# A change to a kernel

A Trainium2 kernel in raw Bass. Each change is traced through the code before it is run; then its result is given, and at the end why.

## The inputs

The reference program's inputs, by name, type and shape:

~~~text
x: float32 [8, 256, 1024]
ctx_4096: float32 [8, 256, 1024]
L0_attn_q_weight: float32 [1024, 1024]
L0_attn_q_scale: float32 [1024]
L0_attn_k_weight: float32 [256, 1024]
L0_attn_k_scale: float32 [256]
L0_attn_v_weight: float32 [256, 1024]
L0_attn_v_scale: float32 [256]
L0_attn_o_weight: float32 [1024, 1024]
L0_attn_o_scale: float32 [1024]
L0_xattn_Wq_d: float32 [1024, 128]
L0_xattn_W_qk: float32 [128, 1024]
L0_xattn_Wkv_d: float32 [1024, 64]
L0_xattn_Wv_u: float32 [64, 1024]
L0_ffn_U1: float32 [1024, 256]
L0_ffn_V1: float32 [256, 5504]
L0_ffn_U2: float32 [2752, 256]
L0_ffn_V2: float32 [256, 1024]
L0_ffn_b1: float32 [5504]
L0_ffn_b2: float32 [1024]
~~~

## The kernel

This version passes the check below. Parts that the changes do not touch are left out, as marked.

~~~python
from contextlib import ExitStack
import concourse.bass as bass
from concourse import mybir
F32 = mybir.dt.float32
F32R = mybir.dt.float32r
F16 = mybir.dt.float16
ALU = mybir.AluOpType
ACT = mybir.ActivationFunctionType
AX = mybir.AxisListType
BATCH, SEQ, D = 8, 256, 1024
P = 128
TOK = BATCH * SEQ
KB = D // P
GT = 512
NG = TOK // GT
TILES = GT // P
GB = GT // SEQ
QT = SEQ // P
HEADS, KV_HEADS = 32, 8
HD = D // HEADS
REP = HEADS // KV_HEADS
KVD = KV_HEADS * HD
KT = KVD // P
UH = GB * REP
HP = REP // 2
SUB = 3 * HD
XH, XD = 16, 64
XPAIRS = XH // 2
LQ = 128
XUH = GB * 2
INTER, RANK = 2752, 256
RB = RANK // P
FB = (INTER + P - 1) // P
FLAST = INTER - (FB - 1) * P
CB = 4
CHUNKS = (FB + CB - 1) // CB
LN_EPS = 1e-5
SIGN_EPS = 1e-8
PASSES = ((0, 0), (0, 1), (1, 0))
AHEAD = 3
LEAD = 2 * UH
Q_STACKS = 4
GROUP_HEADS = KV_HEADS * UH
SELF_UNITS = NG * KV_HEADS
SELF_HEADS = SELF_UNITS * UH
ON_SCALAR = (1, 3, 5, 7)
PT_RING, FOLD_RING = 8, 4
QB, VB, OB = KB, KB + KT, KB + 2 * KT
NSC = OB + KB
def attention_order(first, heads, side, lead):
    order = []
# ... lines 52 to 98 left out
    order = [("ones",), ("scales",), row(0), ("wload", QB), row(1), row(2), row(3), ("scales_out",)]
# ... lines 100 to 113 left out
        def put(i, *piece, side=side):
            side.setdefault(i, []).extend(piece)
# ... lines 116 to 223 left out
def z_turn(g, i):
    return [("turn", "z", g, i // 2, i % 2), ("split", "z", g, i // 2, i % 2)]
# ... lines 226 to 231 left out
    order = [("xg_load", 0, j) for j in range(XPAIRS)]
# ... lines 233 to 261 left out
                side.setdefault(10 + 2 * i, []).append(z_turn(0, i))
            for i, at in enumerate((5, 15)):
                side.setdefault(at, []).append([("u1_load", i)])
                side.setdefault(at + 6, []).append([("u1_split", i)])
                side.setdefault(at + 10, []).append([("u1_rest", i)])
        body, late = attention_order(g * XPAIRS * XUH, XPAIRS * XUH, side, lead)
        order += body
    return order + late
def ffn_order():
    order = [("u2_zero",), ("iw_load", 0), ("b1_load",), ("iw_load", 1)]
    down = lambda g, i: [("down", g, i // 2, i % 2)] + ([("down_out", g, i // 2)] if i % 2 else [])
    for i in range(2 * RB):
        order += down(0, i)
        if i == 1:
            order += [("b2_load",), ("iw", 0, 0)]
    order += [("iw", 0, 1), ("b1",), ("b1_out",)]
    for g in range(NG):
        plan = {f: [] for f in range(FB)}
        if g:
            for i in range(2 * TILES):
                plan[i + 1].append([("y", g - 1, i), ("y_out", g - 1, i)])
                if i in (1, 3):
                    plan[i + 2].append([("y_load", g - 1, i // 2 + 2)])
        if g + 1 < NG:
            for i, f in enumerate((5, 6, 7, 11)):
                plan[f].append([("load", "z", g + 1, i)])
                plan[f + 1].append([("norm", "z", g + 1, i)])
            for i in range(2 * TILES):
                plan[i + 9].append(z_turn(g + 1, i))
            for i in range(2 * RB):
                plan[i + 17].append(down(g + 1, i))
        if g == 0:
            for c in range(2, CHUNKS):
                plan[CB * (c - 2)].insert(0, [("iw_load", c)])
            for i in range(RB):
                plan[3 + CB * i].append([("v2_load", i)])
        plan[FB - 2].append([("y_load", g, 0)])
        plan[FB - 1].append([("y_load", g, 1)])
        if g == NG - 1:
            plan[FB - 1] += [[("y_load", g, 2)], [("y_load", g, 3)]]
        for f in range(FB):
            order.append(("dw", g, f))
            if f + 2 < FB:
                order.append(("iw", g, f + 2))
            elif g + 1 < NG:
                order.append(("iw", g + 1, f + 2 - FB))
            order.append(("gu", g, f))
            order += [piece[0] for piece in plan[f]]
            if f:
                order.append(("z", g, f - 1))
            for piece in plan[f]:
                order += piece[1:]
        order += [("z", g, FB - 1), ("z_out", g)]
    for i in range(2 * TILES):
        order += [("y", NG - 1, i), ("y_out", NG - 1, i)]
    return order
ORDER = self_order() + [("phase", 2)] + cross_order() + [("phase", 3)] + ffn_order()
BANKED = {"scales": "scales_out", "sturn": "sevac", "turn": "split", "row_v": "row_v_out", "row_o": "row_o_out",
          "k": "k_out", "v": "v_out", "q": "q_out", "top": "top_out", "o": "o_out", "lowq": "lowq_out",
          "lowkv": "lowkv_out", "xq": "xq_out", "vup": "vup_out", "xfin": "xfin_out", "b1": "b1_out",
          "down": "down_out", "y": "y_out"}
CHUNKED = ("q", "o", "down", "lowkv")
# ... lines 324 to 332 left out
        elif step[0] in back:
# ... lines 334 to 338 left out
def ordinals(*kinds):
    return {step: i for i, step in enumerate(s for s in ORDER if s[0] in kinds)}
def row_buffers():
    out, before, last, count = {}, {}, {}, {"xin": 0, "xres": 0}
# ... lines 343 to 348 left out
        elif step[0] in ("o_load", "v2_load") or step in (("u1_load", 0), ("raw_load", 1)):
# ... lines 350 to 358 left out
        before[step] = last.get((ring, b))
        last[ring, b] = step
    return out, before
BANK_USE, LENT = bank_uses()
ROWS, ROWS_BEFORE = row_buffers()
SPLIT = ordinals("split")
NORM = ordinals("norm")
BN_OF = {}
# ... lines 367 to 369 left out
ON_VECTOR = [("y", 0, m) for m in range(TILES)]
POOL_NORM = {s: i for i, s in enumerate(s for s in NORM if s[1:] not in ON_VECTOR)}
SIGN = ordinals("sign")
EVAC_SIGN = ordinals("sevac")
STACK = ordinals("k_out", "q_out")
XSTACK = ordinals("xq_out")
STORES = {}
# ... lines 377 to 382 left out
    def __init__(self, eng):
        self.eng, self.met = eng, {}
    def wait_ge(self, sem, value):
        if self.met.get(id(sem), 0) < value:
            self.eng.wait_ge(sem, value)
            self.met[id(sem)] = value
def as_f32(a):
    return a.bitcast(F32) if a.dtype == F32R else a
def build_program(nc, x, ctx_in, wq, qs, wk, ks, wv, vs, wo, os_, wq_d, w_qk, wkv_d, wv_u,
                  u1, v1, u2, v2, b1, b2, out):
    ctx = ExitStack()
    def sb(name, shape, dt, where=ctx):
        return where.enter_context(nc.sbuf_tensor(name, shape, dt))
    def semaphore(name):
        return ctx.enter_context(nc.semaphore(name))
    x1 = nc.dram_tensor("x1_scratch", [TOK, D], F32, kind="Internal").ap()
    x2 = nc.dram_tensor("x2_scratch", [TOK, D], F32, kind="Internal").ap()
# ... lines 400 to 428 left out
    OT = [sb("attnT_hi", [P, KB, GT], F16, mem), sb("attnT_lo", [P, KB, GT], F16, mem)]
# ... lines 430 to 441 left out
    PT = wide[0:PT_RING]
    prob, probT = wide[0:3], wide[3:9]
    mem = ExitStack()
    hi_lo = lambda name, shape: [sb(f"{name}_{n}", shape, F32R, mem) for n in ("hi", "lo")]
# ... lines 446 to 463 left out
    u2_all = sb("u2_all", [P, FB, RANK], F32, mem)
    zT = [sb(f"zT_{n}", [P, RB, GT], F32R, mem) for n in ("hi", "lo")]
    hT3 = [sb(f"hT3_{n}", [P, KB, GT], F32R, mem) for n in ("hi", "lo")]
    u1s = [sb(f"u1_{n}", [P, KB, RANK], F32R, mem) for n in ("hi", "lo")]
    v2s = [sb(f"v2_{n}", [P, RB, D], F32R, mem) for n in ("hi", "lo")]
    v1_all = sb("v1_all", [P, RB, 2, INTER], F32, mem)
    v1s = [[sb(f"v1_{n}{i}", [P, 2, RB, P], F32R, mem) for n in ("hi", "lo")] for i in range(3)]
    u2s = [[sb(f"u2_{n}{i}", [P, RB, P], F32R, mem) for n in ("hi", "lo")] for i in range(3)]
    pT = [[sb(f"pT{i}_{n}", [P, RB, GT], F32R, mem) for n in ("hi", "lo")] for i in range(2)]
    inner = [sb(f"inner{i}", [P, GT], F32, mem) for i in range(2)]
    inner_hl = [sb(f"inner_hl{i}", [P, 2, GT], F32R, mem) for i in range(2)]
    b1c = sb("b1_cols", [P, 2 * FB], F32, mem)
    b2_all = sb("b2_all", [P, D], F32, mem)
    mem.close()
    b1_rows = inner[1]
    bank = [ctx.enter_context(nc.psum_tensor(f"bank{i}", [P, GT], F32)) for i in range(8)]
    tops, tiles, mixed, summed = bank[0:2], bank[2:4], bank[4], bank[5]
    scores, turned, attn, proj = bank[0:3], bank[3:5], bank[5], bank[6:8] + bank[4:6]
    z_banks = bank[4:6]
    names = ("consts scale_landed scale_mixed scale_cols abs chan mean_dve sign sign_set diag row_set "
             "row_copied ln_stat ln_pow ln_done y_applied split_hi split_lo stack_hi stack_lo v_set "
             "v_norm ones_set pre_scored pre_maxed top_hi top_lo tiled tile_exped folded mixed mix_copied summed sum_turned "
             "recip recip_set attn_out attn_hi attn_lo o_dve scored maxed exped flipped valued "
             "raw_vu raw_hi raw_lo cq_hi cq_lo ckv_hi ckv_lo xstack_hi xstack_lo "
             "xv_dve xv_act xrecip xcopied xnormed xadded "
             "u2_zero b1_zero b1_landed b1_set b2_landed u1_hi u1_lo p_hi p_lo v2_hi v2_lo "
             "iw_zero iw_hi iw_lo dw_hi dw_lo gate_up silu inner inner_hi inner_lo z_done z_hi z_lo y_dve").split()
    sem = {n: semaphore(n) for n in names}
    proj_full = [semaphore(f"proj{i}_full") for i in range(4)]
    evacuated = [semaphore(f"turned{i}_evacuated") for i in range(2)]
    landed = {"xin": [semaphore(f"xin{i}_landed") for i in range(3)],
              "xres": [semaphore(f"x_res{i}_landed") for i in range(2)]}
    stored = [semaphore(f"x_res{i}_stored") for i in range(2)]
    top_stacked = [semaphore(f"top_rows{i}_stacked") for i in range(2)]
    stacked = [semaphore(f"hi_lo{i}_stacked") for i in range(2)]
    xstacked = [semaphore(f"xhi_lo{i}_stacked") for i in range(2)]
    xg_landed = [semaphore(f"x_group{j}_landed") for j in range(XPAIRS)]
    x2_stored = [semaphore(f"x2_stored{j}") for j in range(XPAIRS)]
    iw_landed = [semaphore(f"inner_weights{c}_landed") for c in range(CHUNKS)]
    last_stored = [semaphore(f"last_out_stored{m}") for m in range(TILES)]
    def bank_of(*out_step):
        b, use, _ = BANK_USE[out_step]
        return proj[b], proj_full[b], use
# ... lines 507 to 513 left out
        if kind in ("row_v_out", "row_o_out"):
            return sem["row_copied"], 1 if kind == "row_v_out" else at[0] + 2
        if kind in ("k_out", "q_out"):
# ... lines 517 to 534 left out
            return sem["b1_set"], 1
        if kind == "down_out":
            return sem["p_lo"], RB * at[0] + at[1] + 1
        return sem["y_dve"], 2 * (at[0] * 2 * TILES + at[1]) + 2
    def bank_free(e, *out_step):
        giver = BANK_USE[out_step][2]
        if giver:
            e.wait_ge(*copied_out(*giver))
    def row_of(*load_step):
        ring, b, use = ROWS[load_step]
        return row_tile[ring][b], landed[ring][b], 16 * (use + 1)
# ... lines 546 to 552 left out
            return sem["u1_lo"], load[1] + 1
# ... lines 554 to 556 left out
            return sem["v2_lo"], load[1] + 1
        return stored[ROWS[load][1]], 16 * STORES[load]
    def normed(step):
        if step[1:] in ON_VECTOR:
            return sem["y_applied"], step[3] + 1
        return sem["ln_done"], POOL_NORM[step] + 1
    def self_rows_used(e):
        _, full, use = bank_of("q_out", NG - 1, KV_HEADS - 1)
        e.wait_ge(full, use + 1)
    def query_stacks_used(e):
        uses = NG * (KT + KB) // 2
        for b in range(2):
            e.wait_ge(stacked[b], 48 * uses)
        e.wait_ge(sem["tiled"], SELF_HEADS - UH)
    def x1_ready(e, g):
        for m in range(TILES):
            e.wait_ge(*released(("o_load", g, m)))
    def turned_into(ph):
        return hT if ph == "x" else hT3 if ph == "z" else actT[ph]
    def group_turned(e, ph, g):
        e.wait_ge(sem["split_lo"], max(SPLIT["split", ph, g, m, 1] for m in range(TILES)) + 1)
    def rows_low(e):
        for kind in ("lowq_out", "lowkv_out"):
            _, full, use = bank_of(kind, NG - 1)
            e.wait_ge(full, use + 1)
    def turned_free(e, ph, g):
        if ph == "z" and g == 0:
            rows_low(e)
        if ph == "c" and g == 0:
            self_rows_used(e)
        if ph == "y" and g == 0:
            query_stacks_used(e)
        if g:
            last_use = {"x": ("q_out", g - 1, KV_HEADS - 1), "y": ("lowq_out", g - 1), "c": ("lowkv_out", g - 1),
                        "z": ("down_out", g - 1, RB - 1)}[ph]
            _, full, use = bank_of(*last_use)
            e.wait_ge(full, use + 1)
    def x_sums_of(n):
        b, r = divmod(n % XUH, 2)
        return [row_sums[n // XUH % 3][:, b * QT + a, r:r + 1] for a in range(QT)]
    def head_of(n):
        U, i = divmod(n, UH)
        return (*divmod(U, KV_HEADS), *divmod(i, REP))
    def weight_rows(idx):
        if idx < VB:
            tile = rows(wq, idx) if idx < QB else rows(wk, idx - QB)
            return tile.rearrange("(i d) n -> d i n", d=HD)
        if idx < OB:
            return rows(wv, idx - VB)
        return rows(wo, idx - OB)
    def sign_home(idx):
        return sWo[:, :, (idx - OB) * P:(idx - OB + 1) * P] if idx >= OB else sW[:, :, idx * P:(idx + 1) * P]
    def inner_gu(f, n):
        return v1_all[:, :, :, f * P:f * P + n].rearrange("p r s n -> p s r n")
    RAW_SPLIT = {1: 2, 0: 3, 2: 4, 3: 5}
    ROW_FIRST = {"v": (VB, KT), "o": (OB, KB)}
    row_numbers = {("v", 0): 0, ("o", 0): 1, ("o", 1): 2}
    diag_first = {("v", 0): 0, ("o", 0): KT, ("o", 1): KT + 4}
    def tensor_program(e):
        pe = e.eng
        for kind, *at in ORDER:
            if kind == "scales":
                J, full, use = bank_of("scales_out")
                e.wait_ge(sem["consts"], 3)
# ... lines 621 to 695 left out
            elif kind == "pre":
                n = at[0]
                g, tq, b, r = head_of(n)
                U = n // UH
# ... lines 700 to 709 left out
            elif kind == "top":
                U = at[0]
# ... lines 712 to 759 left out
            elif kind == "score":
                n = at[0]
                U = n // XUH
                g, j = divmod(U, XPAIRS)
                b, r = divmod(n % XUH, 2)
                S = scores[n % 3]
# ... lines 766 to 866 left out
            elif kind == "xfin":
                U = at[0]
# ... lines 869 to 874 left out
            elif kind == "b1":
                J, full, use = bank_of("b1_out")
                e.wait_ge(sem["b1_landed"], 64)
                bank_free(e, "b1_out")
                pe.transpose(J[:, 0:2 * FB], b1_rows[0:2 * FB, 0:P], ident[0:2 * FB, 0:2 * FB]).then_inc(full, 1)
            elif kind == "down":
                g, r, c = at
                J, full, use = bank_of("down_out", g, r)
                if c == 0:
                    group_turned(e, "z", g)
                    e.wait_ge(sem["u1_lo"], 2)
                    bank_free(e, "down_out", g, r)
                for kb in range(4 * c, 4 * c + 4):
                    for wp, ap in PASSES:
                        t = pe.matmul(J[:, :], u1s[wp][:, kb, r * P:(r + 1) * P], hT3[ap][:, kb, :],
                                      start=kb == 0 and (wp, ap) == (0, 0), stop=kb == KB - 1 and wp == 1)
                if c == 1:
                    t.then_inc(full, 1)
            elif kind == "gu":
                g, f = at
                W = g * FB + f
                e.wait_ge(sem["iw_lo"], W + 1)
                e.wait_ge(sem["p_lo"], RB * (g + 1))
                for s in range(2):
                    G = bank[(2 * W + s) % 4]
                    if W > 1:
                        e.wait_ge(sem["silu"] if s == 0 else sem["inner"], W - 1)
                    for r in range(RB):
                        for wp, ap in PASSES:
                            t = pe.matmul(G[:, :], v1s[W % 3][wp][:, s, r, :], pT[g % 2][ap][:, r, :],
                                          start=r == 0 and (wp, ap) == (0, 0), stop=r == RB - 1 and wp == 1)
                    t.then_inc(sem["gate_up"], 1)
            elif kind == "z":
                g, f = at
                W = g * FB + f
                e.wait_ge(sem["inner_lo"], W + 1)
                e.wait_ge(sem["dw_lo"], W + 1)
                if f == 0 and g:
                    e.wait_ge(sem["z_lo"], RB * g)
                for r in range(RB):
                    for wp, ap in PASSES:
                        t = pe.matmul(z_banks[r][:, :], u2s[W % 3][wp][:, r, :], inner_hl[W % 2][:, ap, :],
                                      start=f == 0 and (wp, ap) == (0, 0), stop=f == FB - 1 and wp == 1,
                                      skip_group_check=True)
                t.then_inc(sem["z_done"], 1)
            elif kind == "y":
                g, i = at
                m, n = divmod(i, 2)
                J, full, use = bank_of("y_out", g, i)
                e.wait_ge(sem["z_lo"], RB * (g + 1))
                e.wait_ge(sem["v2_lo"], RB)
                bank_free(e, "y_out", g, i)
                for r in range(RB):
# ... lines 928 to 931 left out
    def scalar_program(e):
        act = e.eng
        for kind, *at in ORDER:
            if kind == "abs":
# ... lines 936 to 939 left out
                if k > 1:
                    before = [s for s in SIGN if SIGN[s] == k - 2][0]
                    _, full, use = bank_of("sevac", before[1])
                    e.wait_ge(full, use + 1)
                act.activation(sg[k % 2][:, :], w[:, :], ACT.Abs, accum_out=abs_sum[:, idx:idx + 1]).then_inc(
                    sem["abs"], 1)
            elif kind == "sign":
# ... lines 947 to 949 left out
                e.wait_ge(sem["abs"], k + 1)
                act.activation(sg[k % 2][:, :], w[:, :], ACT.Sign).then_inc(sem["sign"], 1)
            elif kind == "split":
                ph, g, m, half = at
# ... lines 954 to 956 left out
                e.wait_ge(full, use + 1)
                act.activation(hi, J[:, :].rearrange("p (k n) -> p k n", k=4), ACT.Copy).then_inc(sem["split_hi"], 1)
            elif kind in ("k_out", "q_out"):
                J, full, use = bank_of(kind, *at)
# ... lines 961 to 964 left out
                if s > 1:
                    e.wait_ge(stacked[s % 2], 48 * (s // 2))
                act.activation(hl[s % 2][:, 0, :], J[:, :], ACT.Copy, scale=chan[:, idx:idx + 1]).then_inc(
                    sem["stack_hi"], 1)
            elif kind == "top_out":
                U = at[0]
# ... lines 971 to 982 left out
            elif kind == "mix_out":
                U = at[0]
# ... lines 985 to 988 left out
            elif kind == "exp":
                n = at[0]
                U = n // XUH
# ... lines 992 to 1025 left out
            elif kind in ("lowq_out", "lowkv_out"):
# ... lines 1027 to 1029 left out
                if kind == "lowq_out":
                    if g == 0:
                        e.wait_ge(sem["summed"], GB * SELF_UNITS)
                    if g:
                        _, full, use = bank_of("xq_out", g - 1, XPAIRS - 1)
                        e.wait_ge(full, use + 1)
                    act.activation(cq[:, 0, :], J[:, :], ACT.Copy).then_inc(sem["cq_hi"], 1)
                else:
                    if g == 0:
                        e.wait_ge(sem["sign_set"], NSC)
                    if g > 1:
                        e.wait_ge(sem["scored"], (g - 1) * XPAIRS * XUH)
                    act.activation(ckv[g % 2][:, 0, :], J[:, :], ACT.Copy).then_inc(sem["ckv_hi"], 1)
            elif kind == "xq_out":
                J, full, use = bank_of("xq_out", *at)
# ... lines 1045 to 1048 left out
                else:
                    e.wait_ge(sem["summed"], GB * SELF_UNITS)
                    e.wait_ge(sem["mixed"], GB * SELF_UNITS)
                act.activation(xhl[s % 2][:, 0, :], J[:, :], ACT.Copy, scale=XD ** -0.5).then_inc(sem["xstack_hi"], 1)
            elif kind == "vup_out" and at[1] % 2:
                g, i = at
# ... lines 1055 to 1060 left out
            elif kind == "xcopy":
                U = at[0]
                e.wait_ge(sem["valued"], (U + 1) * GB)
                if U > 1:
                    _, full, use = bank_of("xfin_out", U - 2)
                    e.wait_ge(full, use + 1)
                act.activation(OTs[U % 2][:, :], attn[:, :], ACT.Copy).then_inc(sem["xcopied"], 1)
            elif kind == "v2_load":
                i = at[0]
                buf, land, count = row_of("v2_load", i)
                e.wait_ge(land, count)
                act.activation(v2s[0][:, i, :], buf[:, :], ACT.Copy).then_inc(sem["v2_hi"], 1)
            elif kind == "down_out":
                g, r = at
                J, full, use = bank_of("down_out", g, r)
                e.wait_ge(full, use + 1)
                if g > 1:
                    e.wait_ge(sem["gate_up"], 2 * FB * (g - 1))
                act.activation(pT[g % 2][0][:, r, :], J[:, :], ACT.Copy).then_inc(sem["p_hi"], 1)
            elif kind == "iw":
                g, f = at
                W = g * FB + f
                n = P if f < FB - 1 else FLAST
                e.wait_ge(iw_landed[f // CB], iw_total(f // CB))
                if W > 2:
                    e.wait_ge(sem["gate_up"], 2 * (W - 2))
                if n < P:
                    e.wait_ge(sem["iw_zero"], 2 * (g + 1))
                act.activation(v1s[W % 3][0][:, :, :, 0:n], inner_gu(f, n), ACT.Copy).then_inc(sem["iw_hi"], 1)
            elif kind == "dw":
                g, f = at
                W = g * FB + f
                e.wait_ge(iw_landed[f // CB], iw_total(f // CB))
                if W > 2:
                    e.wait_ge(sem["z_done"], W - 2)
                if f == FB - 1:
                    e.wait_ge(sem["u2_zero"], 1)
                act.activation(u2s[W % 3][0][:, :, :], u2_all[:, f, :].rearrange("p (r n) -> p r n", r=RB),
                               ACT.Copy).then_inc(sem["dw_hi"], 1)
            elif kind == "gu":
                g, f = at
                W = g * FB + f
                a = inner[W % 2]
                e.wait_ge(sem["gate_up"], 2 * W + 1)
                e.wait_ge(sem["b1_set"], 1)
                if W > 1:
                    e.wait_ge(sem["inner_lo"], W - 1)
                act.activation(a[:, :], bank[2 * W % 4][:, :], ACT.Silu, bias=b1c[:, f:f + 1]).then_inc(sem["silu"], 1)
                e.wait_ge(sem["inner"], W + 1)
                if W > 1:
                    e.wait_ge(sem["z_done"], W - 1)
                act.activation(inner_hl[W % 2][:, 0, :], a[:, :], ACT.Copy).then_inc(sem["inner_hi"], 1)
            elif kind == "z_out":
                g = at[0]
                e.wait_ge(sem["z_done"], FB * (g + 1))
                if g:
                    _, full, use = bank_of("y_out", g - 1, 2 * TILES - 1)
                    e.wait_ge(full, use + 1)
                for r in range(RB):
                    act.activation(zT[0][:, r, :], z_banks[r][:, :], ACT.Copy).then_inc(sem["z_hi"], 1)
    def iw_total(c):
        return 16 * (3 if (c + 1) * CB * P <= INTER else 4)
    def phase_done(e, phase):
        if phase == 2:
            e.wait_ge(sem["attn_lo"], SELF_UNITS)
            e.wait_ge(sem["attn_out"], SELF_UNITS)
            e.wait_ge(sem["o_dve"], 2 * 2 * TILES * NG)
            e.wait_ge(sem["mixed"], SELF_UNITS * GB)
            e.wait_ge(sem["summed"], SELF_UNITS * GB)
        else:
            e.wait_ge(sem["xadded"], NG * XPAIRS)
            e.wait_ge(sem["xnormed"], NG * XPAIRS)
            for j in range(XPAIRS):
                e.wait_ge(x2_stored[j], 16 * NG)
    def vector_program(e):
        dve = e.eng
        for kind, *at in ORDER:
# ... lines 1138 to 1146 left out
            elif kind == "abs":
# ... lines 1148 to 1150 left out
                e.wait_ge(sem["abs"], k + 1)
                dve.tensor_scalar(s_mean[:, c], abs_sum[:, c], 1.0 / D, SIGN_EPS, ALU.mult, ALU.max).then_inc(
                    sem["mean_dve"], 1)
                e.wait_ge(sem["mean_dve"], k + 1)
                e.wait_ge(sem["scale_cols"], 1)
                dve.scalar_tensor_tensor(chan[:, c], s_mean[:, c], HD ** -0.5 if idx < QB else 1.0, sc[:, c],
                                         ALU.mult, ALU.mult).then_inc(sem["chan"], 1)
            elif kind == "sevac":
                J, full, use = bank_of("sevac", *at)
# ... lines 1160 to 1250 left out
            elif kind == "pre":
                n = at[0]
                g, tq, b, r = head_of(n)
                U = n // UH
# ... lines 1255 to 1260 left out
            elif kind == "top_out":
                U = at[0]
# ... lines 1263 to 1267 left out
            elif kind == "sum_turn":
                U = at[0]
# ... lines 1270 to 1276 left out
            elif kind == "recip_turn":
                U = at[0]
# ... lines 1279 to 1353 left out
            elif kind == "xend":
                U = at[0]
# ... lines 1356 to 1359 left out
            elif kind == "xfin_out":
                U = at[0]
# ... lines 1362 to 1372 left out
            elif kind == "u1_rest":
                i = at[0]
                buf, land, count = row_of("u1_load", i)
                e.wait_ge(sem["u1_hi"], i + 1)
                dve.tensor_tensor(u1s[1][:, 4 * i:4 * i + 4, :], buf[:, :].rearrange("p (k n) -> p k n", k=4),
                                  u1s[0][:, 4 * i:4 * i + 4, :].bitcast(F32), ALU.subtract).then_inc(sem["u1_lo"], 1)
            elif kind == "b1_out":
                J, full, use = bank_of("b1_out")
                e.wait_ge(full, use + 1)
                dve.tensor_copy(b1c[:, :], J[:, 0:2 * FB]).then_inc(sem["b1_set"], 1)
            elif kind == "v2_load":
                i = at[0]
                buf, land, count = row_of("v2_load", i)
                e.wait_ge(sem["v2_hi"], i + 1)
                dve.tensor_tensor(v2s[1][:, i, :], buf[:, :], v2s[0][:, i, :].bitcast(F32),
                                  ALU.subtract).then_inc(sem["v2_lo"], 1)
            elif kind == "down_out":
                g, r = at
                J, full, use = bank_of("down_out", g, r)
                e.wait_ge(sem["p_hi"], RB * g + r + 1)
                t = dve.tensor_tensor(pT[g % 2][1][:, r, :], J[:, :], pT[g % 2][0][:, r, :].bitcast(F32),
                                      ALU.subtract)
                t.then_inc(sem["p_lo"], 1)
            elif kind == "dw":
                g, f = at
                W = g * FB + f
                e.wait_ge(sem["dw_hi"], W + 1)
                dve.tensor_tensor(u2s[W % 3][1][:, :, :], u2_all[:, f, :].rearrange("p (r n) -> p r n", r=RB),
                                  u2s[W % 3][0][:, :, :].bitcast(F32), ALU.subtract).then_inc(sem["dw_lo"], 1)
            elif kind == "gu":
                g, f = at
                W = g * FB + f
                a, b = inner[W % 2], inner_hl[W % 2]
                e.wait_ge(sem["gate_up"], 2 * W + 2)
                e.wait_ge(sem["silu"], W + 1)
                dve.scalar_tensor_tensor(a[:, :], bank[(2 * W + 1) % 4][:, :], b1c[:, FB + f:FB + f + 1], a[:, :],
                                         ALU.add, ALU.mult).then_inc(sem["inner"], 1)
                e.wait_ge(sem["inner_hi"], W + 1)
                dve.tensor_tensor(b[:, 1, :], a[:, :], b[:, 0, :].bitcast(F32), ALU.subtract).then_inc(
                    sem["inner_lo"], 1)
            elif kind == "z_out":
                g = at[0]
                for r in range(RB):
                    e.wait_ge(sem["z_hi"], RB * g + r + 1)
                    dve.tensor_tensor(zT[1][:, r, :], z_banks[r][:, :], zT[0][:, r, :].bitcast(F32),
                                      ALU.subtract).then_inc(sem["z_lo"], 1)
            elif kind == "y_out":
                g, i = at
# ... lines 1421 to 1425 left out
                e.wait_ge(land, count)
                e.wait_ge(sem["b2_landed"], 16)
                dve.tensor_tensor(xs, xs, b2_all[:, n * GT:(n + 1) * GT], ALU.add).then_inc(sem["y_dve"], 1)
                e.wait_ge(full, use + 1)
                e.wait_ge(sem["y_dve"], 2 * j + 1)
                t = dve.tensor_tensor(xs, J[:, :], xs, ALU.add)
                t.then_inc(sem["y_dve"], 1)
    def gpsimd_program(e):
        pool = e.eng
        pool.memset(ident[:, :], 0.0).then_inc(sem["consts"], 1)
        e.wait_ge(sem["consts"], 1)
        pool.affine_select(out=ident[:, :], in_=ident[:, :], compare_op=ALU.not_equal, fill=1.0, base=0,
                           pattern=[[-1, P]], channel_multiplier=1).then_inc(sem["consts"], 1)
        e.wait_ge(sem["consts"], 2)
        pool.tensor_copy(ident16[:, :], ident[:, :]).then_inc(sem["consts"], 1)
        pool.memset(ones[:, :], 1.0).then_inc(sem["consts"], 1)
        pool.memset(neg_half[:, :], -0.5).then_inc(sem["consts"], 1)
        for kind, *at in ORDER:
            if kind == "tile" and at[0] % 2:
# ... lines 1445 to 1448 left out
                pool.tensor_tensor(fold[f % FOLD_RING][:, :], PT[2 * f % PT_RING][:, :], PT[(2 * f + 1) % PT_RING][:, :],
                                   ALU.add).then_inc(sem["folded"], 1)
            elif kind == "norm":
                k = NORM[(kind, *at)]
# ... lines 1453 to 1455 left out
                e.wait_ge(sem["consts"], 5)
                pool.tensor_tensor(st[:, 15:16], st[:, 14:15], neg_half[:, :], ALU.pow).then_inc(sem["ln_pow"], 1)
                if tuple(at) not in ON_VECTOR:
                    e.wait_ge(sem["ln_pow"], k + 1)
                    pool.tensor_scalar(buf[:, :], buf[:, :], st[:, 12:13], st[:, 15:16], ALU.add, ALU.mult).then_inc(
                        sem["ln_done"], 1)
            elif kind == "finish":
                U = at[0]
# ... lines 1464 to 1466 left out
                e.wait_ge(sem["attn_lo"], U)
                pool.tensor_tensor(OTn[:, :], OTs_self[U % 2][:, :], R_sb[:, :], ALU.mult).then_inc(sem["attn_out"], 1)
                e.wait_ge(sem["attn_out"], U + 1)
                if g and tq == 0:
                    _, full, use = bank_of("o_out", g - 1, 2 * TILES - 1)
                    e.wait_ge(full, use + 1)
                pool.tensor_scalar(OT[0][:, tq, :], OTn[:, :], 1.0, 0.0, ALU.mult, ALU.add).then_inc(
                    sem["attn_hi"], 1)
                e.wait_ge(sem["attn_hi"], U + 1)
                pool.tensor_tensor(OT[1][:, tq, :], OTn[:, :], OT[0][:, tq, :], ALU.subtract).then_inc(
                    sem["attn_lo"], 1)
            elif kind == "phase":
                phase_done(e, at[0])
            elif kind == "xfin_out":
                U = at[0]
                g, j = divmod(U, XPAIRS)
                xs = xg[:, :, j * P:(j + 1) * P]
                e.wait_ge(sem["xnormed"], U + 1)
                e.wait_ge(xg_landed[j], 16 * (g + 1))
                pool.tensor_tensor(xs, xs, tmp[U % 2][:, :].rearrange("p (a n) -> p a n", a=TILES),
                                   ALU.add).then_inc(sem["xadded"], 1)
            elif kind == "u2_zero":
                pool.memset(u2_all[:, FB - 1, :], 0.0).then_inc(sem["u2_zero"], 1)
            elif kind == "b1_load":
                pool.memset(b1_rows[0:2 * FB, 0:P], 0.0).then_inc(sem["b1_zero"], 1)
            elif kind == "u1_split":
                i = at[0]
                buf, land, count = row_of("u1_load", i)
                rows_low(e)
                e.wait_ge(land, count)
                pool.tensor_scalar(u1s[0][:, 4 * i:4 * i + 4, :], buf[:, :].rearrange("p (k n) -> p k n", k=4),
                                   1.0, 0.0, ALU.mult, ALU.add).then_inc(sem["u1_hi"], 1)
            elif kind == "iw":
                g, f = at
                W = g * FB + f
                n = P if f < FB - 1 else FLAST
                if n < P:
                    if W > 2:
                        e.wait_ge(sem["gate_up"], 2 * (W - 2))
                    for a in v1s[W % 3]:
                        pool.memset(a[:, :, :, :].bitcast(F32), 0.0).then_inc(sem["iw_zero"], 1)
                hi, lo = v1s[W % 3]
                e.wait_ge(sem["iw_hi"], W + 1)
                pool.tensor_tensor(lo[:, :, :, 0:n], inner_gu(f, n), hi[:, :, :, 0:n].bitcast(F32),
                                   ALU.subtract).then_inc(sem["iw_lo"], 1)
    def sync_program(e):
        sp = e.eng
        reload = []
        for kind, *at in ORDER:
            if kind == "scales":
                for src, n, to in ((qs, KB, 0), (ks, KT, QB), (vs, KT, VB), (os_, KB, OB)):
                    sp.dma_start(sc_rows[to:to + n, :], src.rearrange("(a b) -> a b", b=P)).then_inc(
                        sem["scale_landed"], 16)
            elif kind in ("wload", "load", "o_load", "u1_load", "v2_load", "y_load"):
# ... lines 1521 to 1524 left out
                if kind == "wload":
                    sp.dma_start(buf[:, :], weight_rows(at[0])).then_inc(land, 16)
                elif kind == "load":
                    ph, g, m = at
# ... lines 1529 to 1533 left out
                    src = {"x": x, "y": x1, "c": ctx_in, "z": x2}[ph]
                    sp.dma_start(buf[:, :], rows(src, g * TILES + m)).then_inc(land, 16)
                elif kind == "o_load":
                    sp.dma_start(buf[:, :], rows(x, at[0] * TILES + at[1])).then_inc(land, 16)
                elif kind == "u1_load":
                    i = at[0]
                    sp.dma_start(buf[:, :].rearrange("p (k n) -> p k n", k=4),
                                 u1[i * 4 * P:(i + 1) * 4 * P, :].rearrange("(k p) n -> p k n", p=P)).then_inc(land, 16)
                elif kind == "v2_load":
                    sp.dma_start(buf[:, :], rows(v2, at[0])).then_inc(land, 16)
                else:
                    for j in range(XPAIRS):
                        e.wait_ge(x2_stored[j], 16 * (at[0] + 1))
                    sp.dma_start(buf[:, :], rows(x2, at[0] * TILES + at[1])).then_inc(land, 16)
            elif kind == "k_out":
                g, kt = at
# ... lines 1550 to 1553 left out
                for part, homes in ((0, (0, 1)), (1, (2,))):
                    e.wait_ge(sem["stack_hi"] if part == 0 else sem["stack_lo"], s + 1)
                    for a in homes:
                        sp.dma_start(kst[a * HD:(a + 1) * HD, kt * (P // HD):(kt + 1) * (P // HD), :].bitcast(F32),
                                     b[:, part, :].bitcast(F32)).then_inc(stacked[s % 2], 16)
            elif kind == "q_out":
                g, tq = at
                U = g * KV_HEADS + tq
# ... lines 1562 to 1570 left out
            elif kind == "top_out":
                U = at[0]
# ... lines 1573 to 1586 left out
            elif kind == "raw_load":
# ... lines 1588 to 1598 left out
                elif i == 2:
                    sp.dma_start(buf[:, :], w_qk).then_inc(land, 16)
                else:
                    sp.dma_start(buf[0:XD, :], wv_u).then_inc(land, 16)
                    sp.dma_start(buf[XD:P, :], wv_u).then_inc(sem["raw_vu"], 16)
            elif kind == "xg_load":
                g, j = at
                x1_ready(e, g)
                sp.dma_start(xg[:, :, j * P:(j + 1) * P], cols(x1, g, j)).then_inc(xg_landed[j], 16)
            elif kind == "xq_out":
                g, j = at
# ... lines 1610 to 1615 left out
                for part in range(2):
                    e.wait_ge(sem["xstack_hi"] if part == 0 else sem["xstack_lo"], s + 1)
                    for r in range(2):
                        sp.dma_start(st[part * XD:(part + 1) * XD, r, :].bitcast(F32),
                                     b[r * XD:(r + 1) * XD, part, :].bitcast(F32)).then_inc(xstacked[s % 2], 16)
            elif kind == "xfin_out":
                U = at[0]
                g, j = divmod(U, XPAIRS)
                e.wait_ge(sem["xadded"], U + 1)
                sp.dma_start(cols(x2, g, j), xg[:, :, j * P:(j + 1) * P]).then_inc(x2_stored[j], 16)
                for rg, rj in reload:
                    e.wait_ge(x2_stored[rj], 16 * rg)
                    x1_ready(e, rg)
                    sp.dma_start(xg[:, :, rj * P:(rj + 1) * P], cols(x1, rg, rj)).then_inc(xg_landed[rj], 16)
                reload = [(g + 1, j)] if g + 1 < NG else []
            elif kind == "iw_load":
                c = at[0]
                c0, c1 = c * CB * P, min(INTER, (c + 1) * CB * P)
                f1 = c1 // P
                for half in range(2):
                    sp.dma_start(v1_all[:, :, half, c0:c1],
                                 v1[:, half * INTER + c0:half * INTER + c1].rearrange("(r p) n -> p r n", p=P)
                                 ).then_inc(iw_landed[c], 16)
                sp.dma_start(u2_all[:, c * CB:f1, :],
                             u2[c0:f1 * P, :].rearrange("(f p) n -> p f n", p=P)).then_inc(iw_landed[c], 16)
                if f1 * P < c1:
                    e.wait_ge(sem["u2_zero"], 1)
                    sp.dma_start(u2_all[0:FLAST, FB - 1, :], u2[f1 * P:c1, :]).then_inc(iw_landed[c], 16)
            elif kind == "b1_load":
                e.wait_ge(sem["b1_zero"], 1)
                for i in range(2):
                    sp.dma_start(b1_rows[i * FB:i * FB + FB - 1, 0:P],
                                 b1[i * INTER:i * INTER + (FB - 1) * P].rearrange("(a b) -> a b", b=P)
                                 ).then_inc(sem["b1_landed"], 16)
                    sp.dma_start(b1_rows[i * FB + FB - 1:i * FB + FB, 0:FLAST],
                                 b1[i * INTER + (FB - 1) * P:(i + 1) * INTER].rearrange("(a b) -> a b", a=1)
                                 ).then_inc(sem["b1_landed"], 16)
            elif kind == "b2_load":
                sp.dma_start(b2_all[:, :], b2.rearrange("(o n) -> o n", o=1).to_broadcast([P, D])).then_inc(
                    sem["b2_landed"], 16)
            elif kind == "y_out" and at[1] % 2:
                g, i = at
                m = i // 2
                j = g * 2 * TILES + i
                buf, land, count = row_of("y_load", g, m)
                e.wait_ge(sem["y_dve"], 2 * j + 2)
                if g == NG - 1:
                    sp.dma_start(rows(out, g * TILES + m), buf[:, :]).then_inc(last_stored[m], 16)
                else:
                    sp.dma_start(rows(out, g * TILES + m), buf[:, :]).then_inc(stored[ROWS["y_load", g, m][1]], 16)
        for b in range(2):
            e.wait_ge(stored[b], 16 * max(STORES[s] for s in STORES if ROWS[s][1] == b and s[:2] != ("y_load", NG - 1)))
        for m in range(TILES):
            e.wait_ge(last_stored[m], 16)
    with nc.Block() as block:
        @block.sync
        def _(eng):
            sync_program(Port(eng))
        @block.tensor
        def _(eng):
            tensor_program(Port(eng))
        @block.scalar
        def _(eng):
            scalar_program(Port(eng))
        @block.vector
        def _(eng):
            vector_program(Port(eng))
        @block.gpsimd
        def _(eng):
            gpsimd_program(Port(eng))
    ctx.close()
_INS = ["x", "ctx_4096", "L0_attn_q_weight", "L0_attn_q_scale", "L0_attn_k_weight", "L0_attn_k_scale",
# ... lines 1688 to 1690 left out
def kernel(**inputs):
# ... lines 1692 to 1696 left out
    for name in _INS:
# ... lines 1698 to 1701 left out
        args.append(nc.dram_tensor(f"in_{name}", a.shape, mybir.dt.from_np(a.dtype), kind="ExternalInput").ap())
    args.append(nc.dram_tensor("out", (TOK, D), F32, kind="ExternalOutput").ap())
# ... lines 1704 to 1707 left out
~~~

## The check

Each version is built for the chip and then run in the instruction-level simulator with its race detector on. The run must end, and the outputs must be finite and agree with the reference within bounds. A version can fail by a data race, a semaphore race, a deadlock, NaN or inf, wrong values, a read of memory that it has not written, or a refusal by the build. The simulator fills memory that was never written with NaN and refuses most reads of bytes that still belong to an earlier tile.

## Change 1, to the kernel above

~~~diff
--- before.py
+++ after.py
@@ -268,7 +268,7 @@
         order += body
     return order + late
 def ffn_order():
-    order = [("u2_zero",), ("iw_load", 0), ("b1_load",), ("iw_load", 1)]
+    order = [("iw_load", 0), ("b1_load",), ("iw_load", 1)]
     down = lambda g, i: [("down", g, i // 2, i % 2)] + ([("down_out", g, i // 2)] if i % 2 else [])
     for i in range(2 * RB):
         order += down(0, i)
@@ -279,9 +279,9 @@
         plan = {f: [] for f in range(FB)}
         if g:
             for i in range(2 * TILES):
-                plan[i + 1].append([("y", g - 1, i), ("y_out", g - 1, i)])
+                plan[i + 2].append([("y", g - 1, i), ("y_out", g - 1, i)])
                 if i in (1, 3):
-                    plan[i + 2].append([("y_load", g - 1, i // 2 + 2)])
+                    plan[i + 3].append([("y_load", g - 1, i // 2 + 2)])
         if g + 1 < NG:
             for i, f in enumerate((5, 6, 7, 11)):
                 plan[f].append([("load", "z", g + 1, i)])
@@ -309,9 +309,11 @@
             order += [piece[0] for piece in plan[f]]
             if f:
                 order.append(("z", g, f - 1))
+            elif g:
+                order += [("z", g - 1, FB - 1), ("z_out", g - 1)]
             for piece in plan[f]:
                 order += piece[1:]
-        order += [("z", g, FB - 1), ("z_out", g)]
+    order += [("z", NG - 1, FB - 1), ("z_out", NG - 1)]
     for i in range(2 * TILES):
         order += [("y", NG - 1, i), ("y_out", NG - 1, i)]
     return order
@@ -486,8 +488,8 @@
              "recip recip_set attn_out attn_hi attn_lo o_dve scored maxed exped flipped valued "
              "raw_vu raw_hi raw_lo cq_hi cq_lo ckv_hi ckv_lo xstack_hi xstack_lo "
              "xv_dve xv_act xrecip xcopied xnormed xadded "
-             "u2_zero b1_zero b1_landed b1_set b2_landed u1_hi u1_lo p_hi p_lo v2_hi v2_lo "
-             "iw_zero iw_hi iw_lo dw_hi dw_lo gate_up silu inner inner_hi inner_lo z_done z_hi z_lo y_dve").split()
+             "b1_zero b1_landed b1_set b2_landed u1_hi u1_lo p_hi p_lo v2_hi v2_lo "
+             "iw_hi iw_lo dw_hi dw_lo gate_up silu up_set inner inner_hi inner_lo z_done z_hi z_lo y_dve").split()
     sem = {n: semaphore(n) for n in names}
     proj_full = [semaphore(f"proj{i}_full") for i in range(4)]
     evacuated = [semaphore(f"turned{i}_evacuated") for i in range(2)]
@@ -608,6 +610,9 @@
         return sWo[:, :, (idx - OB) * P:(idx - OB + 1) * P] if idx >= OB else sW[:, :, idx * P:(idx + 1) * P]
     def inner_gu(f, n):
         return v1_all[:, :, :, f * P:f * P + n].rearrange("p r s n -> p s r n")
+    def inner_home(W, part):
+        a = v1s[W % 3][part]
+        return a[:, :, :, :] if W % FB < FB - 1 else a[:, 0, :, :].rearrange("p r (s n) -> p s r n", s=2)
     RAW_SPLIT = {1: 2, 0: 3, 2: 4, 3: 5}
     ROW_FIRST = {"v": (VB, KT), "o": (OB, KB)}
     row_numbers = {("v", 0): 0, ("o", 0): 1, ("o", 1): 2}
@@ -895,7 +900,8 @@
                 W = g * FB + f
                 e.wait_ge(sem["iw_lo"], W + 1)
                 e.wait_ge(sem["p_lo"], RB * (g + 1))
-                for s in range(2):
+                halves = 2 if f < FB - 1 else 1
+                for s in range(halves):
                     G = bank[(2 * W + s) % 4]
                     if W > 1:
                         e.wait_ge(sem["silu"] if s == 0 else sem["inner"], W - 1)
@@ -903,7 +909,7 @@
                         for wp, ap in PASSES:
                             t = pe.matmul(G[:, :], v1s[W % 3][wp][:, s, r, :], pT[g % 2][ap][:, r, :],
                                           start=r == 0 and (wp, ap) == (0, 0), stop=r == RB - 1 and wp == 1)
-                    t.then_inc(sem["gate_up"], 1)
+                    t.then_inc(sem["gate_up"], 2 // halves)
             elif kind == "z":
                 g, f = at
                 W = g * FB + f
@@ -912,7 +918,7 @@
                 if f == 0 and g:
                     e.wait_ge(sem["z_lo"], RB * g)
                 for r in range(RB):
-                    for wp, ap in PASSES:
+                    for wp, ap in PASSES if f < FB - 1 else ((0, 0), (1, 0)):
                         t = pe.matmul(z_banks[r][:, :], u2s[W % 3][wp][:, r, :], inner_hl[W % 2][:, ap, :],
                                       start=f == 0 and (wp, ap) == (0, 0), stop=f == FB - 1 and wp == 1,
                                       skip_group_check=True)
@@ -1084,17 +1090,13 @@
                 e.wait_ge(iw_landed[f // CB], iw_total(f // CB))
                 if W > 2:
                     e.wait_ge(sem["gate_up"], 2 * (W - 2))
-                if n < P:
-                    e.wait_ge(sem["iw_zero"], 2 * (g + 1))
-                act.activation(v1s[W % 3][0][:, :, :, 0:n], inner_gu(f, n), ACT.Copy).then_inc(sem["iw_hi"], 1)
+                act.activation(inner_home(W, 0), inner_gu(f, n), ACT.Copy).then_inc(sem["iw_hi"], 1)
             elif kind == "dw":
                 g, f = at
                 W = g * FB + f
                 e.wait_ge(iw_landed[f // CB], iw_total(f // CB))
                 if W > 2:
                     e.wait_ge(sem["z_done"], W - 2)
-                if f == FB - 1:
-                    e.wait_ge(sem["u2_zero"], 1)
                 act.activation(u2s[W % 3][0][:, :, :], u2_all[:, f, :].rearrange("p (r n) -> p r n", r=RB),
                                ACT.Copy).then_inc(sem["dw_hi"], 1)
             elif kind == "gu":
@@ -1105,11 +1107,13 @@
                 e.wait_ge(sem["b1_set"], 1)
                 if W > 1:
                     e.wait_ge(sem["inner_lo"], W - 1)
-                act.activation(a[:, :], bank[2 * W % 4][:, :], ACT.Silu, bias=b1c[:, f:f + 1]).then_inc(sem["silu"], 1)
+                n = P if f < FB - 1 else FLAST
+                act.activation(a[0:n, :], bank[2 * W % 4][0:n, :], ACT.Silu, bias=b1c[0:n, f:f + 1]).then_inc(
+                    sem["silu"], 1)
                 e.wait_ge(sem["inner"], W + 1)
                 if W > 1:
                     e.wait_ge(sem["z_done"], W - 1)
-                act.activation(inner_hl[W % 2][:, 0, :], a[:, :], ACT.Copy).then_inc(sem["inner_hi"], 1)
+                act.activation(inner_hl[W % 2][0:n, 0, :], a[0:n, :], ACT.Copy).then_inc(sem["inner_hi"], 1)
             elif kind == "z_out":
                 g = at[0]
                 e.wait_ge(sem["z_done"], FB * (g + 1))
@@ -1119,7 +1123,7 @@
                 for r in range(RB):
                     act.activation(zT[0][:, r, :], z_banks[r][:, :], ACT.Copy).then_inc(sem["z_hi"], 1)
     def iw_total(c):
-        return 16 * (3 if (c + 1) * CB * P <= INTER else 4)
+        return 16 * (3 if (c + 1) * CB * P <= INTER else 5)
     def phase_done(e, phase):
         if phase == 2:
             e.wait_ge(sem["attn_lo"], SELF_UNITS)
@@ -1404,6 +1408,18 @@
                 W = g * FB + f
                 a, b = inner[W % 2], inner_hl[W % 2]
                 e.wait_ge(sem["gate_up"], 2 * W + 2)
+                if f == FB - 1:
+                    up = inner[(W + 1) % 2][0:FLAST, :]
+                    e.wait_ge(sem["inner_lo"], W)
+                    e.wait_ge(sem["silu"], W + 1)
+                    dve.tensor_scalar(up, bank[2 * W % 4][FLAST:P, :], b1c[FLAST:P, FB + f:FB + f + 1], None,
+                                      ALU.add).then_inc(sem["up_set"], 1)
+                    e.wait_ge(sem["up_set"], g + 1)
+                    dve.tensor_tensor(a[0:FLAST, :], up, a[0:FLAST, :], ALU.mult).then_inc(sem["inner"], 1)
+                    e.wait_ge(sem["inner_hi"], W + 1)
+                    dve.tensor_tensor(b[FLAST:P, 0, :], a[0:FLAST, :], as_f32(b[0:FLAST, 0, :]),
+                                      ALU.subtract).then_inc(sem["inner_lo"], 1)
+                    continue
                 e.wait_ge(sem["silu"], W + 1)
                 dve.scalar_tensor_tensor(a[:, :], bank[(2 * W + 1) % 4][:, :], b1c[:, FB + f:FB + f + 1], a[:, :],
                                          ALU.add, ALU.mult).then_inc(sem["inner"], 1)
@@ -1485,8 +1501,6 @@
                 e.wait_ge(xg_landed[j], 16 * (g + 1))
                 pool.tensor_tensor(xs, xs, tmp[U % 2][:, :].rearrange("p (a n) -> p a n", a=TILES),
                                    ALU.add).then_inc(sem["xadded"], 1)
-            elif kind == "u2_zero":
-                pool.memset(u2_all[:, FB - 1, :], 0.0).then_inc(sem["u2_zero"], 1)
             elif kind == "b1_load":
                 pool.memset(b1_rows[0:2 * FB, 0:P], 0.0).then_inc(sem["b1_zero"], 1)
             elif kind == "u1_split":
@@ -1500,14 +1514,8 @@
                 g, f = at
                 W = g * FB + f
                 n = P if f < FB - 1 else FLAST
-                if n < P:
-                    if W > 2:
-                        e.wait_ge(sem["gate_up"], 2 * (W - 2))
-                    for a in v1s[W % 3]:
-                        pool.memset(a[:, :, :, :].bitcast(F32), 0.0).then_inc(sem["iw_zero"], 1)
-                hi, lo = v1s[W % 3]
                 e.wait_ge(sem["iw_hi"], W + 1)
-                pool.tensor_tensor(lo[:, :, :, 0:n], inner_gu(f, n), hi[:, :, :, 0:n].bitcast(F32),
+                pool.tensor_tensor(inner_home(W, 1), inner_gu(f, n), as_f32(inner_home(W, 0)),
                                    ALU.subtract).then_inc(sem["iw_lo"], 1)
     def sync_program(e):
         sp = e.eng
@@ -1639,15 +1647,16 @@
                 sp.dma_start(u2_all[:, c * CB:f1, :],
                              u2[c0:f1 * P, :].rearrange("(f p) n -> p f n", p=P)).then_inc(iw_landed[c], 16)
                 if f1 * P < c1:
-                    e.wait_ge(sem["u2_zero"], 1)
-                    sp.dma_start(u2_all[0:FLAST, FB - 1, :], u2[f1 * P:c1, :]).then_inc(iw_landed[c], 16)
+                    for a in range(2):
+                        sp.dma_start(u2_all[a * FLAST:(a + 1) * FLAST, FB - 1, :], u2[f1 * P:c1, :]).then_inc(
+                            iw_landed[c], 16)
             elif kind == "b1_load":
                 e.wait_ge(sem["b1_zero"], 1)
                 for i in range(2):
                     sp.dma_start(b1_rows[i * FB:i * FB + FB - 1, 0:P],
                                  b1[i * INTER:i * INTER + (FB - 1) * P].rearrange("(a b) -> a b", b=P)
                                  ).then_inc(sem["b1_landed"], 16)
-                    sp.dma_start(b1_rows[i * FB + FB - 1:i * FB + FB, 0:FLAST],
+                    sp.dma_start(b1_rows[i * FB + FB - 1:i * FB + FB, i * FLAST:(i + 1) * FLAST],
                                  b1[i * INTER + (FB - 1) * P:(i + 1) * INTER].rearrange("(a b) -> a b", a=1)
                                  ).then_inc(sem["b1_landed"], 16)
             elif kind == "b2_load":
~~~

### Trace

1. Constants: FB = 22, FLAST = 2752 − 21·128 = 64, CHUNKS = 6, RB = 2, NG = 4. The hunks, in order:
 - `ffn_order` loses `u2_zero`.
 - The y pieces go to plan slots 2..9, and their `y_load` to slots 4 and 6.
 - `z(g-1, 21)` and `z_out(g-1)` move into f = 0 of group g; the final pair follows the loop.
 - Semaphores `u2_zero` and `iw_zero` go; `up_set` comes.
 - `inner_home` packs the last block's gate and up columns into half 0 of `v1s`.
 - PE `gu` runs one half for f = 21 and increments `gate_up` by 2; `z` runs two passes.
 - ACT `iw`, `dw`, `gu` are narrowed; `iw_total(5)` becomes 80.
 - DVE `gu` gets a special branch for f = 21.
 - Pool drops both memsets and writes through `inner_home`.
 - SP loads the last u2 rows twice and puts the up bias in columns 64..127.

2. Shapes of the packed weights. `a[:, 0, :, :]` is [128, 2, 128]; `"p r (s n) -> p s r n"` with s = 2 gives [128, 2, 2, 64]. `inner_gu(21, 64)` is also [128, 2, 2, 64]. For each r, columns 0..63 are gate and 64..127 are up. PE reads `v1s[W % 3][wp][:, 0, r, :]`, all 128 columns written, in the hi and the lo tile. Half 1 is not read for this block, so the dropped zeroing leaves no unwritten read.

3. Do the `v1s` overwrites stay ordered? ACT still waits `gate_up >= 2 * (W - 2)`, which covers block W−3, the slot's last reader. Pool waits `iw_hi >= W + 1`, which follows that ACT wait. The removed Pool wait belonged only to the memset.

4. Count of `gate_up`: ordinary blocks add 1+1, the last adds `2 // 1 = 2`. After block W the value is 2W+2, so after W = 21 it is 44, as `down_out` expects with `2 * FB * (g - 1)`. ACT waits 2W+1 = 43, met by the jump from 42 to 44; DVE waits 44. One in-order engine makes all increments. The Trainium skill says compute semaphores increment by 1 among its key constraints, while DMAs use 16; the increment of 2 on a matmul is thus a residual build question, not shown by the code to be refused.

5. Bias. Rows 21 and 43 of `b1_rows` get columns 0..63 and 64..127, over a memset of [0:44, 0:128] and `b1_zero`. After the transpose, `b1c[0:64, 21]` is gate bias and `b1c[64:128, 43]` is up bias. The reads are `b1c[0:n, f]` and `b1c[FLAST:P, FB + f]`, matching.

6. Banks. W = 21 writes bank 2 only. W = 22 writes banks 0 and 1. W = 23 (g = 1, f = 1) rewrites bank 2 after waiting only `silu >= 22`. Can DVE still be reading the up half of bank 2 then? The `silu` count does not cover the `up_set` read. PE order, however, has `z(0, 21)` in f = 0, before `gu(1, 1)`, and it waits `inner_lo >= 22`. That increment comes after DVE waited `up_set`. The line `e.wait_ge(sem["inner_lo"], W + 1)` closes it. The same holds at W = 45 and 67.

7. Scratch `up = inner[(W + 1) % 2]`: for W = 21 it is `inner[0]`, last used by block 20. DVE's read of it is covered by `inner_lo >= 21`; ACT's copy by `inner_hi >= 21`, waited on in block 20. The next writer is ACT's silu of W = 22, which waits only `inner_lo >= 21`. Could it overwrite `up` too early? ACT first passes `wait_ge(sem["inner"], 22)` in block 21, and `inner` 22 is raised by the multiply that reads `up`. Closed.

8. `up_set` rises once per group, so the wait g+1 is exact. The DVE read of `a` follows `silu >= W + 1`. The multiply takes both SBUF inputs at partition 0. The subtraction takes `a[0:64]` and `b[0:64, 0, :]`, both at partition 0, and writes partitions 64..127. The two-input quadrant hazard in the Trainium skill therefore does not arise. `tensor_scalar` has one tensor from PSUM at 64 and its SBUF scalar at 64. ACT and DVE reads of bank 2 are separated by `silu`. Rounded F32R bytes come from F32R-typed outputs.

9. `inner_hl[W % 2]`: ACT fills partitions 0..63 after `z_done >= W - 1`; DVE fills 64..127 after `inner_hi >= W + 1`. All 128 partitions of part 0 are fresh. `u2_all[0:64, 21]` and `[64:128, 21]` both hold the last 64 rows, so passes (0,0) and (1,0) give u2hi·(hi+lo) + u2lo·(hi+lo). The extra lo·lo term only refines. `stop` falls on wp = 1. Values are right.

10. Landing counts: chunk 5 has two v1 loads, one u2 load for block 20, and two tail loads: 5·16 = 80. Chunk 4 ends at 2560 ≤ 2752 and keeps 48. Does losing `u2_zero` expose earlier-phase bytes? Chunk 5 is issued at g = 0, f = 12. SP has already waited `b1_zero`, which Pool raises after `phase_done(e, 3)`. Closed for those bytes. SP's own phase handling is not printed and is not altered here.

11. Delayed z, tested for deadlock at g = 1. ACT `gu(1,0)` waits `z_done >= 21`; PE issued `z(0,20)` during f = 21, before `gu(1,0)`. PE then does `z(0,21)`, giving 22. ACT reaches `z_out(0)` after `gu(1,0)`; DVE raises `z_lo` to 2. PE `z(1,0)` in f = 1 waits `z_lo >= 2`, and `y(0,0)` in f = 2 waits the same. ACT `dw(1,1)` at W = 23 needs `z_done >= 21`. No cycle. For the last group, `z(3,21)` and `z_out(3)` precede the y steps.

12. `zT` reuse: `z_out(1)` waits `y_out(0,7)` full; that y is at slot 9 of g = 1, and `z_out(1)` is in g = 2. Rows: `y_out(0,1)` is in slot 3, the `y_load` for m = 2 in slot 4, its first use `y_out(0,4)` in slot 6; m = 3 loads in slot 6 and is used in slot 8. All on SP in store-then-load order.

13. Slot 9 now holds both `y(g-1,7)` and the first `z_turn`. The order becomes y, turn, z, y_out, split. Two projection uses are open together. `bank_uses` and `copied_out` are left out, so the assignment itself cannot be traced. With two alternating banks, turn's giver would be `y_out(6)`, complete in slot 8, and the next turn's giver `y_out(7)`, issued in slot 9. Nothing printed makes a cycle.

14. Weighing: no printed race, wrong count or unwritten read survives. The riskiest access is the DVE read of bank 2's upper half against `gu(g+1, 1)`, closed by PE's earlier `inner_lo` wait in `z(g, 21)`. The remaining risks are the increment of 2 and the unseen bank assignment. The forecast is a pass.

Verdict before the run: it passes the check (chance of passing: 82 in 100).

### Result

The version passed the check. It also gave the right result on a Trainium2 chip.

## Why change 1 passed

A near version failed with a data race:

~~~text
RaceCondition: Single-core race (core 0)
WRITE(inner0) without proper synchronization with prior op READ(inner0) which is DVE instruction #1281, but this WRITE is only synchronized with DVE instructions through #1280.
Prior Instruction I-16154 : DVE TensorTensor wait:S[inner_hi]>=21 out=[dt.float32r@inner_hl0_set+512:[[1024, 128], [1, 512]]] in=[dt.float32@inner0_set:[[512, 128], [1, 512]], dt.float32@inner_hl0_set:[[1024, 128], [1, 512]]] op=AluOpType.subtract  update:S[inner_lo]++1
[cut]
~~~

From that version to this one:

~~~diff
--- before.py
+++ after.py
@@ -1411,5 +1411,5 @@
                 if f == FB - 1:
                     up = inner[(W + 1) % 2][0:FLAST, :]
-                    e.wait_ge(sem["inner_hi"], W)
+                    e.wait_ge(sem["inner_lo"], W)
                     e.wait_ge(sem["silu"], W + 1)
                     dve.tensor_scalar(up, bank[2 * W % 4][FLAST:P, :], b1c[FLAST:P, FB + f:FB + f + 1], None,
~~~

The easiest break is the reuse of `inner` as scratch. At W = 21, `up = inner[(W + 1) % 2][0:FLAST, :]` is `inner[0]`, block 20's own `a`. Block 20's last DVE instruction, the subtract, reads it and raises `inner_lo` to 21. Here `e.wait_ge(sem["inner_lo"], W)` waits for 21, so the `tensor_scalar` that writes `up` follows that read.

The near version waited `inner_hi >= 21`. That is the count the subtract itself waited for, as the message prints for I-16154 (`wait:S[inner_hi]>=21`, `update:S[inner_lo]++1`), so it shows only that the ACT copy ended, not the subtract. `silu >= 22` does not help: the ACT silu of block 21 waited `inner_lo >= 20`. Hence the write was ordered only through DVE instruction #1280, while the read is #1281. The message does not name the writer, but the one line that differs is the wait in front of this `tensor_scalar`. Its `inner_hi >= 21` reaches back, through the ACT copy's wait on `inner >= 21`, only to the `scalar_tensor_tensor` just before the subtract.

The deciding rule is the race detector's, read from the message together with the one-line repair: DVE queue order alone does not order a write after an earlier DVE read. The Trainium skill's measured same-engine hazard is read-after-write; harm from this order on a chip is not run.

The trace in hindsight. The forecast was right. Step 7 decided it: it names `inner[0]`, block 20 as its last user, and "DVE's read of it is covered by `inner_lo >= 21`", exactly the wait that the near version lacked. No step that the verdict rests on is false. Step 1 is loose where it says that ACT `iw` and `dw` are narrowed: `iw` is repacked at the same size, and `dw` only loses its `u2_zero` wait.

Step 14 ranked the read of bank 2 as riskiest; the near run instead points at the scratch write, which step 7 had closed. Step 13 guessed two alternating banks, with most of `bank_uses` and part of `copied_out` left out. Step 12 gives issue order for the row reuse; the wait that makes a load follow the finished store is in left-out lines. Step 10 leaves SP's phase handling open.

The result settles, for this version, the `gate_up` increment of 2 and the bank assignment: no refusal and no deadlock, and right values on the chip.

To carry over. When a change borrows a ring buffer as scratch, find the last instruction that reads the old contents, even on the same engine, and check that a wait or an explicit drain shows that instruction complete, as a wait for the count which it raises does and a wait for the count it waited for does not.
